# A change to a kernel

A Trainium2 kernel in Tile for eight cores. Each change is traced through the code before it is run; then its result is given, and at the end why.

## The inputs

From the reference program:

~~~python
kernel_name = 'mk_decoder_postln_d1_seqx_r8_3fd1f5'
~~~

The reference program's inputs, by name, type and shape, before any split over the cores:

~~~text
x: bfloat16 [16, 128, 128]
ctx_1024: bfloat16 [16, 128, 128]
L0_attn_w_qkv: bfloat16 [384, 128]
L0_attn_w_out: bfloat16 [128, 128]
L0_attn_b_out: bfloat16 [128]
L0_xattn_Wq: bfloat16 [128, 8]
L0_xattn_bq: bfloat16 [8]
L0_xattn_Wout: bfloat16 [128, 128]
L0_xattn_bout: bfloat16 [128]
L0_ffn_Wg: bfloat16 [128, 8]
L0_ffn_bg: bfloat16 [8]
L0_ffn_W1: bfloat16 [8, 128, 256]
L0_ffn_b1: bfloat16 [8, 256]
L0_ffn_W2: bfloat16 [8, 256, 128]
L0_ffn_b2: bfloat16 [8, 128]
L0_ffn_gamma: bfloat16 [128]
L0_ffn_beta: bfloat16 [128]
~~~

## The kernel

This version passes the check below. Lines that stand in the diff are not repeated here, as marked.

~~~python
import numpy as np
# ... lines 2 to 13 stand in the diff
def _tables():
    L = 128
    t = np.arange(L)
    f_of = np.concatenate([np.arange(65), np.arange(1, 64)])
    is_cos = np.arange(128) <= 64
    ang = 2 * np.pi * ((t[:, None] * f_of[None, :]) % L) / L
    c, s = np.cos(ang), np.sin(ang)
    f1 = np.where(is_cos[None, :], c, s)
    f2 = np.where(is_cos[None, :], s, c)
    ga = np.where(is_cos[None, :], c, -c)
    gb = s
    w = np.where((f_of == 0) | (f_of == 64), 1.0, 2.0)
    iw = (np.where(is_cos[None, :], c, -s) * w[None, :] / L / 128.0).T
# ... lines 27 to 52 stand in the diff
    out = outs[0]
    ins = {k: (v if isinstance(v, bass.AP) else v[:]) for k, v in ins.items()}
    dft_np, rope_np, cb_np = _tables()
    dft_d = nc.inline_tensor(dft_np, name="c_dft")
# ... lines 57 to 72 stand in the diff
        xwout = T([128, 128], BF, "xWout")
        wg = T([128, 8], BF, "wg")
# ... lines 75 to 286 stand in the diff
        nm = T([128, 1], F32, "nm")
# ... lines 288 to 336 stand in the diff
        S.activation(sh[:], sh[:], AF.Exp)
        V.tensor_tensor(mk[:], lg[:], mg[:, :, 1:2].to_broadcast([128, 2, 8]), op=ALU.is_ge)
        V.tensor_tensor(mk[:], mk[:], sh[:], op=ALU.mult)
        sg = T([128, 2], F32, "sg")
# ... lines 341 to 401 stand in the diff
~~~

## The check

Each version is built for the chip and then run in the instruction-level simulator with its race detector on. The run must end, and the outputs must be finite and agree with the reference within bounds. A version can fail by a data race, a semaphore race, a deadlock, NaN or inf, wrong values, a read of memory that it has not written, or a refusal by the build. The simulator fills memory that was never written with NaN and refuses most reads of bytes that still belong to an earlier tile. Tile gives a tile its slot at its first write; tiles of one tag take their slots in the order in which the code first writes them, while other ready work may be reordered; a deadlock over slots is found when the kernel is built.

## Change 1, to the kernel above

~~~diff
--- before.py
+++ after.py
@@ -2,12 +2,16 @@
 import ml_dtypes
 from concourse import mybir
 import concourse.bass as bass
+from concourse.libnrt import ArmIdentity
+from concourse.kernels.custom_comms.operand import get_peer_info
 BF = mybir.dt.bfloat16
 F32 = mybir.dt.float32
 AF = mybir.ActivationFunctionType
 ALU = mybir.AluOpType
 AX = mybir.AxisListType
+ET = mybir.EngineType
 G8 = [list(range(8))]
+PA = {a.logical: a.pa for a in (ArmIdentity(k, n=128) for k in range(128))}
 def input_shard_spec():
     m = ("core_a", "core_b", "hbm")
     return {"x": (m, None, None), "ctx_1024": (m, None, None)}
@@ -27,26 +31,24 @@
     ta = c.T
     tb = np.where(is_cos[None, :], s, -s).T
     f1w = f1 * w[None, :] / L
-    dft = np.concatenate([f1, f2, ga, gb, iw, ta, tb, f1w], axis=1).astype(np.float32)
+    pos = (2 * (np.arange(128)[:, None] % 64) + np.arange(2)[None, :])
+    f1p = f1[pos].reshape(128, 256)
+    f2p = f2[pos].reshape(128, 256)
+    dft = np.concatenate([ga, gb, f1, f2, f1p, f2p, f1w, iw, ta, tb], axis=1).astype(np.float32)
     inv = 1.0 / 10000.0 ** (np.arange(0, 8, 2, dtype=np.float32) / 8)
     fr = np.arange(128, dtype=np.float32)[:, None] * inv[None, :]
     co, si = np.cos(fr), np.sin(fr)
     e = np.arange(128)
-    cosT = co[:, e % 4].T
-    sinT = si[:, e % 4].T
-    sc = 8.0 ** -0.5
+    rope = np.concatenate([co[:, e % 4].T, si[:, e % 4].T], axis=1).astype(np.float32)
     mask = np.zeros((128, 4))
     for hh in range(4):
         mask[(e // 8) % 4 == hh, hh] = 1.0
-    rope = np.concatenate([cosT * sc, cosT, sinT * sc, sinT, mask], axis=1).astype(np.float32)
-    ident = np.eye(128)
-    J = np.eye(128) - 1.0 / 128
     perm = np.zeros((128, 128))
     for h in range(16):
         for d in range(4):
             perm[h * 8 + d + 4, h * 8 + d] = -1.0
             perm[h * 8 + d, h * 8 + d + 4] = 1.0
-    cb = np.concatenate([ident, J, perm], axis=1).astype(ml_dtypes.bfloat16)
+    cb = np.concatenate([np.eye(128), perm, np.eye(128) - 1.0 / 128, mask], axis=1).astype(ml_dtypes.bfloat16)
     return dft, rope, cb
 def kernel(tc, ins, outs):
     nc = tc.nc
@@ -57,16 +59,25 @@
     rope_d = nc.inline_tensor(rope_np, name="c_rope")
     cb_d = nc.inline_tensor(cb_np, name="c_cb")
     V, S, PE, GP = nc.vector, nc.scalar, nc.tensor, nc.gpsimd
-    with tc.sbuf_pool(name="sb", bufs=1) as sb, tc.psum_pool(name="ps", bufs=1) as ps:
+    with tc.sbuf_pool(name="sb", bufs=1) as sb, tc.psum_pool(name="ps", bufs=1) as ps, \
+            tc.manual_schedule(engines={ET.PE, ET.DVE, ET.Activation}):
         def T(shape, dt, name):
             return sb.tile(shape, dt, name=name)
-        def PS(shape, tag, bufs):
-            return ps.tile(shape, F32, name=tag, tag=tag, bufs=bufs)
+        def PS(tag, shape):
+            full = ps.tile([128, 1024] if tag == "big" else [128, 512], F32, name=tag, tag=tag,
+                           bufs=2 if tag in ("big", "pp") else 1)
+            n = int(np.prod(shape[1:]))
+            ap = full[0:shape[0], 0:n]
+            if len(shape) == 3:
+                ap = ap.rearrange("p (a b) -> p a b", b=shape[2])
+            elif len(shape) == 4:
+                ap = ap.rearrange("p (a b c) -> p a b c", b=shape[2], c=shape[3])
+            return ap
         xn = T([128, 2, 128], BF, "xn")
         wq = T([128, 3, 128], BF, "wqkv")
-        cb = T([128, 384], BF, "cb")
-        rope = T([128, 516], F32, "rope")
-        dft = T([128, 1024], F32, "dft")
+        cb = T([128, 388], BF, "cb")
+        rope = T([128, 2, 128], F32, "rope")
+        dft = T([128, 1536], F32, "dft")
         cx = T([128, 2, 128], BF, "cx")
         wo = T([128, 128], BF, "wo")
         smallw = T([128, 8], BF, "xWq")
@@ -75,212 +86,232 @@
         bcol = T([128, 2], BF, "bcol")
         bqb = T([128, 8], BF, "bqb")
         bgb = T([128, 8], BF, "bgb")
-        w1 = T([128, 8, 256], BF, "w1")
+        w1 = T([128, 2048], BF, "w1")
         w2 = T([128, 8, 2, 128], BF, "w2")
-        b1 = T([128, 8, 2], BF, "b1")
+        b1 = T([1, 2048], BF, "b1")
         b2 = T([8, 128], BF, "b2")
         gmb = T([128, 128], BF, "gmb")
         btb = T([128, 128], BF, "btb")
-        nc.sync.dma_start(out=xn[:], in_=ins["x"].rearrange("b s d -> s b d"))
-        nc.scalar.dma_start(out=wq[:], in_=ins["L0_attn_w_qkv"].rearrange("(c p) d -> p c d", p=128))
-        nc.gpsimd.dma_start(out=cb[:], in_=cb_d[:, :])
-        nc.sync.dma_start(out=rope[:], in_=rope_d[:, :])
-        nc.scalar.dma_start(out=cx[:], in_=ins["ctx_1024"].rearrange("b s d -> s b d"))
+        nc.sync.dma_start(out=cb[:], in_=cb_d[:, :])
+        nc.scalar.dma_start(out=xn[:], in_=ins["x"].rearrange("b (q j) d -> (b q) j d", j=2))
+        nc.sync.dma_start(out=wq[:], in_=ins["L0_attn_w_qkv"].rearrange("(c p) d -> p c d", p=128))
+        nc.scalar.dma_start(out=rope[:].rearrange("p k s -> p (k s)"), in_=rope_d[:, :])
+        nc.sync.dma_start(out=cx[:], in_=ins["ctx_1024"].rearrange("b s d -> s b d"))
         nc.sync.dma_start(out=wo[:], in_=ins["L0_attn_w_out"])
+        nc.sync.dma_start(out=dft[:, 0:512], in_=dft_d[:, 0:512])
+        nc.sync.dma_start(out=w1[:].rearrange("p (e f) -> p e f", e=8), in_=ins["L0_ffn_W1"].rearrange("e d f -> d e f"))
+        nc.sync.dma_start(out=dft[:, 512:1536], in_=dft_d[:, 512:1536])
+        nc.sync.dma_start(out=w2[:].rearrange("p e c d -> p e (c d)"),
+                          in_=ins["L0_ffn_W2"].rearrange("e (p c) d -> p e (c d)", c=2))
         nc.gpsimd.dma_start(out=smallw[:], in_=ins["L0_xattn_Wq"])
         nc.gpsimd.dma_start(out=bqb[:], in_=ins["L0_xattn_bq"].unsqueeze(0).to_broadcast([128, 8]))
         nc.gpsimd.dma_start(out=bcol[:, 0:1], in_=ins["L0_attn_b_out"].unsqueeze(1))
+        nc.gpsimd.dma_start(out=b1[:], in_=ins["L0_ffn_b1"].rearrange("e f -> (e f)").unsqueeze(0))
+        nc.gpsimd.dma_start(out=xwout[:], in_=ins["L0_xattn_Wout"])
+        nc.gpsimd.dma_start(out=wg[:], in_=ins["L0_ffn_Wg"])
         nc.gpsimd.dma_start(out=bcol[:, 1:2], in_=ins["L0_xattn_bout"].unsqueeze(1))
-        nc.sync.dma_start(out=dft[:], in_=dft_d[:, :])
-        nc.gpsimd.dma_start(out=wg[:], in_=ins["L0_ffn_Wg"])
-        nc.gpsimd.dma_start(out=xwout[:], in_=ins["L0_xattn_Wout"])
         nc.gpsimd.dma_start(out=bgb[:], in_=ins["L0_ffn_bg"].unsqueeze(0).to_broadcast([128, 8]))
-        nc.sync.dma_start(out=w1[:], in_=ins["L0_ffn_W1"].rearrange("e d f -> d e f"))
-        nc.sync.dma_start(out=w2[:].rearrange("p e c d -> p e (c d)"),
-                          in_=ins["L0_ffn_W2"].rearrange("e (p c) d -> p e (c d)", c=2))
-        nc.gpsimd.dma_start(out=b1[:], in_=ins["L0_ffn_b1"].rearrange("e (p c) -> p e c", c=2))
         nc.gpsimd.dma_start(out=b2[:], in_=ins["L0_ffn_b2"])
         nc.gpsimd.dma_start(out=gmb[:], in_=ins["L0_ffn_gamma"].unsqueeze(0).to_broadcast([128, 128]))
         nc.gpsimd.dma_start(out=btb[:], in_=ins["L0_ffn_beta"].unsqueeze(0).to_broadcast([128, 128]))
-        ident, J, perm = cb[:, 0:128], cb[:, 128:256], cb[:, 256:384]
-        F1, F2, GA, GB, IW, TA, TB, F1W = (dft[:, i * 128:(i + 1) * 128] for i in range(8))
-        cosqk = rope[:, 0:256].rearrange("p (k s) -> p k s", k=2)
-        sinqk = rope[:, 256:512].rearrange("p (k s) -> p k s", k=2)
-        hmask = rope[:, 512:516]
+        ident, perm, J, hmask = cb[:, 0:128], cb[:, 128:256], cb[:, 256:384], cb[:, 384:388]
+        GA, GB, F1, F2 = (dft[:, i * 128:(i + 1) * 128] for i in range(4))
+        FP = [dft[:, 512 + i * 256:768 + i * 256].rearrange("p (j f) -> p j f", j=2) for i in range(2)]
+        F1W, IW, TA, TB = (dft[:, 1024 + i * 128:1152 + i * 128] for i in range(4))
+        zt = T([128, 512], BF, "zt")
+        V.memset(zt[:], 0.0)
         eps = T([128, 1], F32, "eps")
         V.memset(eps[:], 1e-5)
+        nm128 = T([128, 128], BF, "nm128")
+        V.memset(nm128[:], -1.0 / 128)
+        orow = T([1, 128], BF, "orow")
+        V.memset(orow[:], 1.0 / 128)
         vaug = T([128, 2, 16, 9], BF, "vaug")
         V.memset(vaug[:], 1.0)
         S.preload_act_table_set("natural_log_exp_and_others")
+        warm = PS("O", [128, 512])
+        def spin(n, w=512):
+            for _ in range(n):
+                PE.matmul(warm[:, 0:w], lhsT=zt[:, 0:128], rhs=zt[:, 0:w], start=True, stop=True, skip_group_check=True)
         def rstd_of(out_ap, var_ap):
             tmp = T([128, 2], F32, f"lnv{rstd_of.n}")
             rstd_of.n += 1
-            S.activation(tmp[:], var_ap, AF.Ln, bias=eps[:])
-            S.activation(out_ap, tmp[:], AF.Exp, scale=-0.5)
+            tmp = tmp[:, 0:var_ap.free_size()]
+            S.activation(tmp, var_ap, AF.Ln, bias=eps[:])
+            S.activation(out_ap, tmp, AF.Exp, scale=-0.5)
         rstd_of.n = 0
+        def slots(t):
+            return t.rearrange("e (p j) -> e j p", j=2)
+        spin(4)
         xT = T([128, 256], BF, "xT")
-        p = PS([128, 256], "pp", 2)
+        p = PS("Y", [128, 2, 128])
+        for j in range(2):
+            PE.matmul(p[:, j, :], lhsT=xn[:, j, :], rhs=ident, start=True, stop=True)
+        V.tensor_copy(slots(xT[:]), p)
+        spin(4, 128)
+        wT = T([128, 5, 128], BF, "wT")
+        p = PS("big", [128, 5, 128])
+        for i, (c, r) in enumerate([(0, ident), (1, ident), (0, perm), (1, perm), (2, ident)]):
+            PE.matmul(p[:, i, :], lhsT=wq[:, c, :], rhs=r, start=True, stop=True)
+        S.copy(wT[:, 0:2, :], p[:, 0:2, :])
+        V.tensor_copy(wT[:, 2:4, :], p[:, 2:4, :])
+        S.copy(wT[:, 4, :], p[:, 4, :])
+        hm4 = T([128, 4, 128], BF, "hm4")
+        GP.tensor_copy(hm4[:], hmask.unsqueeze(2).to_broadcast([128, 4, 128]))
+        spin(4, 128)
+        pq = []
         for b in range(2):
-            PE.matmul(p[:, b * 128:(b + 1) * 128], lhsT=xn[:, b, :], rhs=ident, start=True, stop=True)
-        V.tensor_copy(xT[:], p[:])
-        wT = T([128, 5, 128], BF, "wT")
-        p = PS([128, 512], "S", 2)
-        for i, (c, r) in enumerate([(0, ident), (1, ident), (0, perm), (1, perm)]):
-            PE.matmul(p[:, i * 128:(i + 1) * 128], lhsT=wq[:, c, :], rhs=r, start=True, stop=True)
-        S.copy(wT[:, 0:4, :].rearrange("p c e -> p (c e)"), p[:])
-        p = PS([128, 128], "pp", 2)
-        PE.matmul(p[:], lhsT=wq[:, 2, :], rhs=ident, start=True, stop=True)
-        S.copy(wT[:, 4, :], p[:])
-        pq = PS([128, 2, 256], "ST", 2)
-        pr = PS([128, 2, 256], "ST", 2)
-        for i in range(2):
-            PE.matmul(pq[:, i, :], lhsT=wT[:, i, :], rhs=xT[:], start=True, stop=True)
-        for i in range(2):
-            PE.matmul(pr[:, i, :], lhsT=wT[:, 2 + i, :], rhs=xT[:], start=True, stop=True)
+            q = PS("pp", [128, 4, 128])
+            for i in range(4):
+                PE.matmul(q[:, i, :], lhsT=wT[:, i, :], rhs=xT[:, b * 128:(b + 1) * 128], start=True, stop=True)
+            pq.append(q)
+        pvp = PS("Y", [128, 2, 16, 8])
+        for b in range(2):
+            PE.matmul(pvp[:, b], lhsT=xT[:, b * 128:(b + 1) * 128], rhs=wT[:, 4, :], start=True, stop=True)
+        S.copy(vaug[:, :, :, 0:8], pvp)
         t1 = T([128, 2, 2, 128], F32, "t1")
         t2 = T([128, 2, 2, 128], F32, "t2")
-        qk = T([128, 2, 256], BF, "qk")
-        cosB = cosqk.unsqueeze(2).to_broadcast([128, 2, 2, 128])
-        sinB = sinqk.unsqueeze(2).to_broadcast([128, 2, 2, 128])
-        V.tensor_tensor(t1[:], pq[:].rearrange("p k (b s) -> p k b s", b=2), cosB, op=ALU.mult)
-        V.tensor_tensor(t2[:], pr[:].rearrange("p k (b s) -> p k b s", b=2), sinB, op=ALU.mult)
-        V.tensor_tensor(qk[:].rearrange("p k f -> p (k f)"), t1[:].rearrange("p k b s -> p (k b s)"),
-                        t2[:].rearrange("p k b s -> p (k b s)"), op=ALU.add)
-        qm = T([128, 4, 256], BF, "qm")
-        km = T([128, 4, 256], BF, "km")
-        for hh in range(4):
-            V.tensor_scalar(qm[:, hh, :], qk[:, 0, :], hmask[:, hh:hh + 1], None, op0=ALU.mult)
-            GP.tensor_scalar(km[:, hh, :], qk[:, 1, :], hmask[:, hh:hh + 1], None, op0=ALU.mult)
-        p = PS([128, 256], "pp", 2)
-        for b in range(2):
-            PE.matmul(p[:, b * 128:(b + 1) * 128], lhsT=xT[:, b * 128:(b + 1) * 128], rhs=wT[:, 4, :], start=True, stop=True)
-        S.copy(vaug[:, :, :, 0:8], p[:].rearrange("p (b h d) -> p b h d", b=2, h=16))
-        smf = T([128, 8], F32, "smf")
+        qk = T([128, 2, 2, 128], BF, "qk")
+        qm = T([128, 2, 4, 128], BF, "qm")
+        def rope_b(b):
+            cosB = rope[:, 0:1, :].to_broadcast([128, 2, 128])
+            sinB = rope[:, 1:2, :].to_broadcast([128, 2, 128])
+            V.tensor_tensor(t1[:, b], pq[b][:, 0:2, :], cosB, op=ALU.mult)
+            V.tensor_tensor(t2[:, b], pq[b][:, 2:4, :], sinB, op=ALU.mult)
+            V.tensor_tensor(qk[:, b], t1[:, b], t2[:, b], op=ALU.add)
+            V.tensor_tensor(qm[:, b], qk[:, b, 0:1, :].to_broadcast([128, 4, 128]), hm4[:], op=ALU.mult)
+        pT = T([128, 2, 4, 512], BF, "pT")
+        po = PS("O", [128, 2, 16, 9])
+        on = T([128, 2, 128], BF, "on")
+        rl = T([128, 2, 16], F32, "rl")
+        oT = T([128, 256], BF, "oT")
+        def scores(b, gp):
+            q = PS("big", [128, 2, 512])
+            for gg in range(2):
+                r = slice(64 * gp + 32 * gg, 64 * gp + 32 * gg + 32)
+                PE.matmul(q[:, gg, :], lhsT=qk[r, b, 1, :], rhs=qm[r, b], start=True, stop=True)
+            S.activation(pT[:, b, 2 * gp:2 * gp + 2, :], q, AF.Exp, scale=float(8.0 ** -0.5))
+        def pv_(b, gp):
+            for hh in range(8):
+                h = 8 * gp + hh
+                PE.matmul(po[:, b, h, :], lhsT=pT[:, b, h // 4, (h % 4) * 128:(h % 4 + 1) * 128], rhs=vaug[:, b, h, :],
+                          start=True, stop=True)
+        def norm(b):
+            V.reciprocal(rl[:, b], po[:, b, :, 8])
+            V.tensor_tensor(on[:, b, :].rearrange("p (h d) -> p h d", d=8), po[:, b, :, 0:8],
+                            rl[:, b].unsqueeze(2).to_broadcast([128, 16, 8]), op=ALU.mult)
+            p = PS("pp", [128, 128])
+            PE.matmul(p, lhsT=on[:, b, :], rhs=ident, start=True, stop=True)
+            V.tensor_copy(oT[:, b * 128:(b + 1) * 128], p)
+        rope_b(0)
+        scores(0, 0)
+        scores(0, 1)
+        rope_b(1)
         rhsX = T([128, 136], BF, "rhsX")
         wlo = T([128, 8], BF, "wlo")
         rhsO = T([128, 136], BF, "rhsO")
-        woc = T([128, 136], BF, "woc")
-        V.tensor_copy(rhsX[:, 0:128], J)
-        p = PS([128, 8], "pp", 2)
-        PE.matmul(p[:], lhsT=J, rhs=smallw[:], start=True, stop=True)
-        V.tensor_copy(rhsX[:, 128:136], p[:])
-        V.tensor_tensor(wlo[:], p[:], rhsX[:, 128:136], op=ALU.subtract)
-        p = PS([128, 136], "pp", 2)
-        PE.matmul(p[:], lhsT=wo[:], rhs=rhsX[:], start=True, stop=True)
-        S.copy(rhsO[:], p[:])
+        GP.tensor_copy(rhsX[:, 0:128], J)
+        p = PS("pp", [128, 8])
+        PE.matmul(p, lhsT=J, rhs=smallw[:], start=True, stop=True)
+        V.tensor_copy(rhsX[:, 128:136], p)
+        V.tensor_tensor(wlo[:], p, rhsX[:, 128:136], op=ALU.subtract)
+        pv_(0, 0)
+        scores(1, 0)
+        pv_(0, 1)
+        scores(1, 1)
+        p = PS("pp", [128, 136])
+        PE.matmul(p, lhsT=wo[:], rhs=rhsX[:], start=True, stop=True)
+        V.tensor_copy(rhsO[:], p)
         cT = T([128, 256], BF, "cT")
-        p = PS([128, 256], "pp", 2)
+        p = PS("pp", [128, 256])
         for b in range(2):
             PE.matmul(p[:, b * 128:(b + 1) * 128], lhsT=cx[:, b, :], rhs=ident, start=True, stop=True)
-        S.copy(cT[:], p[:])
+        V.tensor_copy(cT[:], p)
+        norm(0)
         kv = T([128, 2, 8], F32, "kv")
-        p = PS([128, 16], "pp", 2)
+        p = PS("pp", [128, 2, 8])
         for b in range(2):
-            PE.matmul(p[:, b * 8:(b + 1) * 8], lhsT=cT[:, b * 128:(b + 1) * 128], rhs=smallw[:], start=True, stop=True)
-        V.tensor_tensor(kv[:], p[:].rearrange("p (b d) -> p b d", b=2), bqb[:].unsqueeze(1).to_broadcast([128, 2, 8]), op=ALU.add)
-        kvf = kv[:].rearrange("p b d -> p (b d)")
-        p = PS([128, 64], "pp", 2)
+            PE.matmul(p[:, b, :], lhsT=cT[:, b * 128:(b + 1) * 128], rhs=smallw[:], start=True, stop=True)
+        V.tensor_tensor(kv[:], p, bqb[:].unsqueeze(1).to_broadcast([128, 2, 8]), op=ALU.add)
+        py = PS("Y", [128, 2, 136])
+        for j in range(2):
+            xs = slots(xT[:])[:, j, :]
+            PE.matmul(py[:, j, :], lhsT=xs, rhs=rhsX[:], start=(j == 0), stop=False, skip_group_check=True)
+            PE.matmul(py[:, j, 128:136], lhsT=xs, rhs=wlo[:], start=False, stop=False, skip_group_check=True)
+            PE.matmul(py[:, j, :], lhsT=bcol[:, 0:1].to_broadcast([128, 128]), rhs=rhsX[:], start=False, stop=False, skip_group_check=True)
+        p = PS("pp", [128, 4, 16])
         for i, m in enumerate([GA, GB, F1, F2]):
-            PE.matmul(p[:, i * 16:(i + 1) * 16], lhsT=m, rhs=kvf, start=True, stop=True)
-        KV = T([128, 64], F32, "KV")
-        V.tensor_copy(KV[:], p[:])
-        xwf = T([128, 128], F32, "xwf")
-        V.tensor_copy(xwf[:], xwout[:])
-        p = PS([128, 128], "pp", 2)
-        PE.matmul(p[:], lhsT=xwf[:], rhs=F1W, start=True, stop=True)
-        woT = T([128, 128], BF, "woT")
-        S.copy(woT[:], p[:])
-        rhsG = T([128, 136], BF, "rhsG")
-        idG = T([128, 136], F32, "idG")
-        V.tensor_copy(rhsG[:, 0:128], J)
-        V.tensor_copy(idG[:, 0:128], ident)
-        V.tensor_copy(idG[:, 128:136], wg[:])
-        p = PS([128, 8], "pp", 2)
-        PE.matmul(p[:], lhsT=J, rhs=wg[:], start=True, stop=True)
-        V.tensor_copy(rhsG[:, 128:136], p[:])
-        p = PS([128, 136], "pp", 2)
-        PE.matmul(p[:], lhsT=woT[:], rhs=rhsG[:], start=True, stop=True)
-        S.copy(woc[:], p[:])
-        negm = T([128, 2, 16], BF, "negm")
-        pT = T([128, 2, 4, 512], BF, "pT")
-        po = PS([128, 2, 16, 9], "O", 1)
-        for b in range(2):
-            bs = slice(b * 128, (b + 1) * 128)
-            for g in range(4):
-                r = slice(32 * g, 32 * g + 32)
-                p = PS([128, 512], "S", 2)
-                PE.matmul(p[:], lhsT=qk[r, 0, bs], rhs=km[r, :, bs], start=True, stop=True)
-                V.tensor_reduce(negm[:, b, 4 * g:4 * g + 4], p[:].rearrange("p (h k) -> p h k", h=4),
-                                axis=AX.X, op=ALU.max, negate=True)
-                q = PS([128, 512], "ST", 2)
-                PE.matmul(q[:], lhsT=qk[r, 1, bs], rhs=qm[r, :, bs], start=True, stop=False)
-                for hh in range(4):
-                    h = 4 * g + hh
-                    PE.matmul(q[:, hh * 128:(hh + 1) * 128], lhsT=negm[:, b, h:h + 1].to_broadcast([128, 128]),
-                              rhs=ident, start=False, stop=(hh == 3))
-                S.activation(pT[:, b, g, :], q[:], AF.Exp)
-                for hh in range(4):
-                    h = 4 * g + hh
-                    PE.matmul(po[:, b, h, :], lhsT=pT[:, b, g, hh * 128:(hh + 1) * 128], rhs=vaug[:, b, h, :],
-                              start=True, stop=True)
-        rl = T([128, 2, 16], F32, "rl")
-        V.reciprocal(rl[:], po[:, :, :, 8])
-        on = T([128, 2, 128], BF, "on")
-        V.tensor_tensor(on[:].rearrange("p b (h d) -> p (b h) d", d=8), po[:, :, :, 0:8].rearrange("p b h d -> p (b h) d"),
-                        rl[:].rearrange("p b h -> p (b h)").unsqueeze(2).to_broadcast([128, 32, 8]), op=ALU.mult)
-        p = PS([128, 256], "pp", 2)
-        for b in range(2):
-            PE.matmul(p[:, b * 128:(b + 1) * 128], lhsT=on[:, b, :], rhs=ident, start=True, stop=True)
-        oT = T([128, 256], BF, "oT")
-        V.tensor_copy(oT[:], p[:])
+            PE.matmul(p[:, i, :], lhsT=m, rhs=kv[:].rearrange("p b d -> p (b d)"), start=True, stop=True)
+        KK = T([128, 32], F32, "KK")
+        VV = T([128, 2, 2, 2, 4], F32, "VV")
+        V.tensor_copy(KK[:].rearrange("p (i c) -> p i c", i=2), p[:, 0:2, :])
+        V.tensor_copy(VV[:].rearrange("p i j b v -> p i j (b v)"), p[:, 2:4, :].rearrange("p i (b v j) -> p i j (b v)", b=2, j=2))
+        pv_(1, 0)
+        w1b = T([128, 2048], BF, "w1b")
+        def bias_rows(i):
+            p = PS("pp", [128, 512])
+            cs = slice(i * 512, i * 512 + 512)
+            PE.matmul(p, lhsT=nm128[:], rhs=w1[:, cs], start=True, stop=False)
+            PE.matmul(p, lhsT=orow[:], rhs=b1[:, cs], start=False, stop=True)
+            return p, cs
+        p, cs = bias_rows(0)
+        V.tensor_tensor(w1b[:, cs], p, w1[:, cs], op=ALU.add)
+        pv_(1, 1)
+        norm(1)
+        isq = float(128.0 ** -0.5)
         var1 = T([128, 2], F32, "var1")
         rs1 = T([128, 2], F32, "rs1")
         junk = T([128, 128], BF, "junk")
-        py = PS([128, 2, 136], "Y", 1)
+        st6 = T([128, 6], F32, "st6")
+        mv1 = T([128, 2], F32, "mv1")
+        for j in range(2):
+            PE.matmul(py[:, j, :], lhsT=slots(oT[:])[:, j, :], rhs=rhsO[:], start=False, stop=(j == 1), skip_group_check=True)
+        S.activation(junk[:], py[:, 0, 0:128], AF.Square, scale=isq, accum_out=var1[:, 0:1])
+        V.bn_stats(st6[:], py[:, 1, 0:128])
+        V.bn_aggr(mv1[:], st6[:])
+        rs1 = T([128, 2], F32, "rs1")
+        rstd_of(rs1[:, 0:1], var1[:, 0:1])
+        rstd_of(rs1[:, 1:2], mv1[:, 1:2])
+        qv = T([128, 2, 8], F32, "qv")
+        for j in range(2):
+            V.scalar_tensor_tensor(qv[:, j, :], in0=py[:, j, 128:136], scalar=rs1[:, j:j + 1], in1=bqb[:], op0=ALU.mult, op1=ALU.add)
+        p = PS("pp", [128, 2, 2, 8])
         for b in range(2):
-            bs = slice(b * 128, (b + 1) * 128)
-            PE.matmul(py[:, b, :], lhsT=xT[:, bs], rhs=rhsX[:], start=(b == 0), stop=False, skip_group_check=True)
-            PE.matmul(py[:, b, 128:136], lhsT=xT[:, bs], rhs=wlo[:], start=False, stop=False, skip_group_check=True)
-            PE.matmul(py[:, b, :], lhsT=bcol[:, 0:1].to_broadcast([128, 128]), rhs=rhsX[:], start=False, stop=False, skip_group_check=True)
-        for b in range(2):
-            bs = slice(b * 128, (b + 1) * 128)
-            PE.matmul(py[:, b, :], lhsT=oT[:, bs], rhs=rhsO[:], start=False, stop=True, skip_group_check=True)
-        isq = float(128.0 ** -0.5)
-        for b in range(2):
-            S.activation(junk[:], py[:, b, 0:128], AF.Square, scale=isq, accum_out=var1[:, b:b + 1])
-        rstd_of(rs1[:], var1[:])
-        qv = T([128, 2, 8], F32, "qv")
-        x1 = T([128, 2, 128], F32, "x1")
-        for b in range(2):
-            V.scalar_tensor_tensor(qv[:, b, :], in0=py[:, b, 128:136], scalar=rs1[:, b:b + 1], in1=bqb[:], op0=ALU.mult, op1=ALU.add)
-        p = PS([128, 32], "pp", 2)
-        for i, m in enumerate([F1, F2]):
-            PE.matmul(p[:, i * 16:(i + 1) * 16], lhsT=m, rhs=qv[:].rearrange("p b d -> p (b d)"), start=True, stop=True)
+            hs = slice(64 * b, 64 * b + 64)
+            for i in range(2):
+                for j in range(2):
+                    PE.matmul(p[:, i, b, :], lhsT=FP[i][hs, j, :], rhs=qv[hs, j, :], start=(j == 0), stop=(j == 1))
         pj = T([128, 32], F32, "pj")
         pv = T([128, 1], F32, "pv")
         pall = T([128, 8], F32, "pall")
-        V.tensor_tensor_reduce(out=pj[:], in0=p[:], in1=KV[:, 0:32], scale=1.0, scalar=0.0, op0=ALU.mult, op1=ALU.add, accum_out=pv[:])
+        V.tensor_tensor_reduce(out=pj[:], in0=p.rearrange("p i b d -> p (i b d)"), in1=KK[:], scale=1.0, scalar=0.0, op0=ALU.mult, op1=ALU.add, accum_out=pv[:])
         with tc.collective(replica_groups=G8, shared_outs=[pall[:]], sems=1) as cc:
             (recv,) = cc.sems
             inc = cc.remote_dma_broadcast_einops(pall[:], pv[:], remote_sem=recv, repeat="R p f -> S p (R f)")
             cc.wait_inc(recv, inc, acquire=[pall[:]])
-        for b in range(2):
-            V.tensor_scalar(x1[:, b, :], py[:, b, 0:128], rs1[:, b:b + 1], None, op0=ALU.mult)
-        idf = idG[:, 0:128]
-        x1T = T([128, 256], F32, "x1T")
-        p = PS([128, 256], "S", 2)
-        for b in range(2):
-            PE.matmul(p[:, b * 128:(b + 1) * 128], lhsT=x1[:, b, :], rhs=idf, start=True, stop=True)
-        S.copy(x1T[:], p[:])
-        py2 = PS([128, 2, 136], "Y", 1)
-        for b in range(2):
-            PE.matmul(py2[:, b, :], lhsT=x1T[:, b * 128:(b + 1) * 128], rhs=idG[:], start=(b == 0), stop=False, skip_group_check=True)
-        for b in range(2):
-            PE.matmul(py2[:, b, :], lhsT=bcol[:, 1:2].to_broadcast([128, 128]), rhs=rhsG[:], start=False, stop=False, skip_group_check=True)
+        x1 = T([128, 2, 128], F32, "x1")
+        idG = T([128, 136], F32, "idG")
+        rhsG = T([128, 136], BF, "rhsG")
+        GP.tensor_copy(idG[:, 0:128], ident)
+        GP.tensor_copy(idG[:, 128:136], wg[:])
+        GP.tensor_copy(rhsG[:, 0:128], J)
+        xwf = T([128, 128], F32, "xwf")
+        GP.tensor_copy(xwf[:], xwout[:])
+        V.tensor_scalar(x1[:, 0, :], py[:, 0, 0:128], rs1[:, 0:1], None, op0=ALU.mult)
+        S.mul(x1[:, 1, :], py[:, 1, 0:128], rs1[:, 1:2])
         psum1 = T([128, 1], F32, "psum1")
         V.reduce_sum(psum1[:], pall[:], axis=AX.X)
-        pc = PS([128, 128], "pp", 2)
-        PE.matmul(pc[:], lhsT=psum1[:].to_broadcast([128, 128]), rhs=IW, start=True, stop=True)
+        woT = T([128, 128], BF, "woT")
+        p = PS("pp", [128, 128])
+        PE.matmul(p, lhsT=xwf[:], rhs=F1W, start=True, stop=True)
+        S.copy(woT[:], p)
+        x1T = T([128, 256], F32, "x1T")
+        p = PS("pp", [128, 2, 128])
+        for j in range(2):
+            PE.matmul(p[:, j, :], lhsT=x1[:, j, :], rhs=idG[:, 0:128], start=True, stop=True)
+        S.copy(x1T[:].rearrange("p (j s) -> p j s", j=2), p)
+        pc = PS("big", [128, 128])
+        PE.matmul(pc, lhsT=psum1[:].to_broadcast([128, 128]), rhs=IW, start=True, stop=True)
         m8 = T([128, 8], F32, "m8")
         m8b = T([128, 8], F32, "m8b")
         c2 = T([128, 128], F32, "c2")
@@ -288,49 +319,72 @@
         ew = T([128, 128], F32, "ew")
         wv = T([128, 128], F32, "wv")
         ws = T([128, 1], F32, "ws")
-        V.max(m8[:], pc[:])
-        GP.tensor_scalar(nm[:], m8[:, 0:1], -1.0, None, op0=ALU.mult)
-        S.activation(ew[:], pc[:], AF.Exp, bias=nm[:])
-        V.match_replace(c2[:], in_to_replace=m8[:], in_values=pc[:], imm_value=-1e30)
-        V.max(m8b[:], c2[:])
-        V.scalar_tensor_tensor(wv[:], in0=pc[:], scalar=m8b[:, 2:3], in1=ew[:], op0=ALU.is_ge, op1=ALU.mult, accum_out=ws[:])
         rw = T([128, 1], F32, "rw")
-        V.reciprocal(rw[:], ws[:])
         ab = T([128, 2], F32, "ab")
         tj = T([128, 128], F32, "tj")
-        V.tensor_tensor_reduce(out=tj[:], in0=wv[:], in1=TA, scale=rw[:], scalar=0.0, op0=ALU.mult, op1=ALU.add, accum_out=ab[:, 0:1])
         tj2 = T([128, 128], F32, "tj2")
-        V.tensor_tensor_reduce(out=tj2[:], in0=wv[:], in1=TB, scale=rw[:], scalar=0.0, op0=ALU.mult, op1=ALU.add, accum_out=ab[:, 1:2])
         ra = T([128, 16], F32, "ra")
-        rr = T([128, 2, 16, 8], BF, "rr")
-        V.tensor_scalar(ra[:], KV[:, 32:48], ab[:, 0:1], None, op0=ALU.mult)
         rs = T([128, 16], F32, "rsm")
-        V.scalar_tensor_tensor(rs[:], in0=KV[:, 48:64], scalar=ab[:, 1:2], in1=ra[:], op0=ALU.mult, op1=ALU.add)
-        V.tensor_copy(rr[:], rs[:].rearrange("p (b d) -> p b d", b=2).unsqueeze(2).to_broadcast([128, 2, 16, 8]))
-        for b in range(2):
-            PE.matmul(py2[:, b, :], lhsT=rr[:, b, :, :].rearrange("p r d -> p (r d)"), rhs=woc[:], start=False, stop=True, skip_group_check=True)
-        var2 = T([128, 2], F32, "var2")
+        rr = T([128, 4, 16, 4], BF, "rr")
+        V.max(m8[:], pc)
+        S.mul(nm[:], m8[:, 0:1], -1.0)
+        V.match_replace(c2[:], in_to_replace=m8[:], in_values=pc, imm_value=-1e30)
+        S.activation(ew[:], pc, AF.Exp, bias=nm[:])
+        V.max(m8b[:], c2[:])
+        V.scalar_tensor_tensor(wv[:], in0=pc, scalar=m8b[:, 2:3], in1=ew[:], op0=ALU.is_ge, op1=ALU.mult, accum_out=ws[:])
+        V.tensor_tensor_reduce(out=tj[:], in0=wv[:], in1=TA, scale=1.0, scalar=0.0, op0=ALU.mult, op1=ALU.add, accum_out=ab[:, 0:1])
+        V.tensor_tensor_reduce(out=tj2[:], in0=wv[:], in1=TB, scale=1.0, scalar=0.0, op0=ALU.mult, op1=ALU.add, accum_out=ab[:, 1:2])
+        V.reciprocal(rw[:], ws[:])
+        VVf = VV[:].rearrange("p i j b v -> p i (j b v)")
+        V.tensor_scalar(ra[:], VVf[:, 0, :], ab[:, 0:1], None, op0=ALU.mult)
+        V.scalar_tensor_tensor(rs[:], in0=VVf[:, 1, :], scalar=ab[:, 1:2], in1=ra[:], op0=ALU.mult, op1=ALU.add)
+        V.tensor_scalar(rr[:], rs[:].rearrange("p (c v) -> p c v", v=4).unsqueeze(2).to_broadcast([128, 4, 16, 4]), rw[:], None, op0=ALU.mult)
+        p = PS("pp", [128, 8])
+        PE.matmul(p, lhsT=J, rhs=wg[:], start=True, stop=True)
+        S.copy(rhsG[:, 128:136], p)
+        py2 = PS("Y", [128, 2, 136])
+        for j in range(2):
+            PE.matmul(py2[:, j, :], lhsT=x1T[:, j * 128:(j + 1) * 128], rhs=idG[:], start=(j == 0), stop=False, skip_group_check=True)
+        woc = T([128, 136], BF, "woc")
+        p = PS("pp", [128, 136])
+        PE.matmul(p, lhsT=woT[:], rhs=rhsG[:], start=True, stop=True)
+        S.copy(woc[:], p)
+        for j in range(2):
+            PE.matmul(py2[:, j, :], lhsT=bcol[:, 1:2].to_broadcast([128, 128]), rhs=rhsG[:], start=False, stop=False, skip_group_check=True)
+        c1 = T([128, 3, 512], BF, "c1")
+        for i in range(1, 4):
+            p, cs = bias_rows(i)
+            S.copy(c1[:, i - 1, :], p)
+            GP.tensor_tensor(w1b[:, cs], c1[:, i - 1, :], w1[:, cs], op=ALU.add)
+        warm = PS("O", [128, 512])
+        spin(4)
+        for j in range(2):
+            PE.matmul(py2[:, j, :], lhsT=rr[:, 2 * j:2 * j + 2].rearrange("p b u v -> p (b u v)"), rhs=woc[:], start=False, stop=(j == 1), skip_group_check=True)
+        var2 = T([128, 1], F32, "var2")
+        mv2 = T([128, 2], F32, "mv2")
+        st6b = T([128, 6], F32, "st6b")
         rs2 = T([128, 2], F32, "rs2")
-        for b in range(2):
-            S.activation(junk[:], py2[:, b, 0:128], AF.Square, scale=isq, accum_out=var2[:, b:b + 1])
-        rstd_of(rs2[:], var2[:])
+        S.activation(junk[:], py2[:, 0, 0:128], AF.Square, scale=isq, accum_out=var2[:])
+        V.bn_stats(st6b[:], py2[:, 1, 0:128])
+        V.bn_aggr(mv2[:], st6b[:])
+        rstd_of(rs2[:, 0:1], var2[:])
+        rstd_of(rs2[:, 1:2], mv2[:, 1:2])
+        spin(4)
         x2 = T([128, 2, 128], F32, "x2")
         x2b = T([128, 2, 128], BF, "x2b")
         lg = T([128, 2, 8], F32, "lg")
-        for b in range(2):
-            S.mul(x2b[:, b, :], py2[:, b, 0:128], rs2[:, b:b + 1])
-        for b in range(2):
-            V.scalar_tensor_tensor(lg[:, b, :], in0=py2[:, b, 128:136], scalar=rs2[:, b:b + 1], in1=bgb[:], op0=ALU.mult, op1=ALU.add)
-        for b in range(2):
-            V.tensor_scalar(x2[:, b, :], py2[:, b, 0:128], rs2[:, b:b + 1], None, op0=ALU.mult)
         x2T = T([128, 256], BF, "x2T")
-        p = PS([128, 256], "pp", 2)
-        for b in range(2):
-            PE.matmul(p[:, b * 128:(b + 1) * 128], lhsT=x2b[:, b, :], rhs=ident, start=True, stop=True)
-        V.tensor_copy(x2T[:], p[:])
+        V.tensor_scalar(x2b[:, 0, :], py2[:, 0, 0:128], rs2[:, 0:1], 1.0, op0=ALU.mult, op1=ALU.add)
+        S.activation(x2b[:, 1, :], py2[:, 1, 0:128], AF.Identity, scale=rs2[:, 1:2], bias=1.0)
+        p = PS("pp", [128, 2, 128])
+        for j in range(2):
+            PE.matmul(p[:, j, :], lhsT=x2b[:, j, :], rhs=ident, start=True, stop=True)
+        for j in range(2):
+            V.scalar_tensor_tensor(lg[:, j, :], in0=py2[:, j, 128:136], scalar=rs2[:, j:j + 1], in1=bgb[:], op0=ALU.mult, op1=ALU.add)
+        S.copy(x2T[:].rearrange("p (j s) -> p j s", j=2), p)
         mg = T([128, 2, 8], F32, "mg")
-        for b in range(2):
-            V.max(mg[:, b, :], lg[:, b, :])
+        for j in range(2):
+            V.max(mg[:, j, :], lg[:, j, :])
         sh = T([128, 2, 8], F32, "sh")
         mk = T([128, 2, 8], F32, "mk")
         V.tensor_tensor(sh[:], lg[:], mg[:, :, 0:1].to_broadcast([128, 2, 8]), op=ALU.subtract)
@@ -341,61 +395,112 @@
         V.reduce_sum(sg[:], mk[:], axis=AX.X)
         V.reciprocal(sg[:], sg[:])
         gt = T([128, 2, 8], F32, "gt")
+        gtb = T([128, 2, 8], BF, "gtb")
         V.tensor_tensor(gt[:], mk[:], sg[:].unsqueeze(2).to_broadcast([128, 2, 8]), op=ALU.mult)
-        gtb = T([128, 2, 8], BF, "gtb")
         V.tensor_copy(gtb[:], gt[:])
-        p = PS([8, 256], "pp", 2)
-        for b in range(2):
-            PE.matmul(p[:, b * 128:(b + 1) * 128], lhsT=gtb[:, b, :], rhs=ident, start=True, stop=True)
-        gT = T([8, 256], BF, "gT")
-        S.copy(gT[:], p[:])
-        pb = PS([128, 2, 128], "pp", 2)
-        for b in range(2):
-            PE.matmul(pb[:, b, :], lhsT=gT[:, b * 128:(b + 1) * 128], rhs=b2[:], start=True, stop=True)
+        ht = T([128, 8, 2, 256], BF, "ht")
+        pr = T([128, 3, 2, 2, 128], BF, "pr")
         acc = T([128, 2, 128], F32, "acc")
-        V.tensor_tensor(acc[:], pb[:], x2[:], op=ALU.add)
-        ht = T([128, 8, 2, 256], BF, "ht")
-        w1v = w1[:].rearrange("d e (f c) -> d e c f", c=2)
-        for e in range(8):
-            ph = PS([128, 2, 256], "S", 2) if e % 2 == 0 else PS([128, 2, 256], "ST", 2)
+        w1v = w1b[:].rearrange("d (e f c) -> d e c f", e=8, c=2)
+        pa = PS("O", [128, 2, 128])
+        def hid(e, ph):
             for c in range(2):
                 PE.matmul(ph[:, c, :], lhsT=w1v[:, e, c, :], rhs=x2T[:], start=True, stop=True)
-            S.activation(ht[:, e, 0, :], ph[:, 0, :], AF.Relu, bias=b1[:, e, 0:1])
-            if e % 2:
-                S.activation(ht[:, e, 1, :], ph[:, 1, :], AF.Relu, bias=b1[:, e, 1:2])
-            else:
-                V.tensor_scalar(ht[:, e, 1, :], ph[:, 1, :], b1[:, e, 1:2], 0.0, op0=ALU.add, op1=ALU.max)
-            pz = PS([128, 2, 128], "pp", 2)
-            for b in range(2):
+        def outp(e, pz):
+            for j in range(2):
                 for c in range(2):
-                    PE.matmul(pz[:, b, :], lhsT=ht[:, e, c, b * 128:(b + 1) * 128], rhs=w2[:, e, c, :], start=(c == 0), stop=(c == 1))
-            for b in range(2):
-                V.scalar_tensor_tensor(acc[:, b, :], in0=pz[:, b, :], scalar=gt[:, b, e:e + 1], in1=acc[:, b, :], op0=ALU.mult, op1=ALU.add)
-        def ln_stats(src, nm_):
-            st = T([128, 2, 6], F32, nm_ + "st")
-            mv = T([128, 2, 2], F32, nm_ + "mv")
-            r = T([128, 2], F32, nm_ + "r")
-            for b in range(2):
-                V.bn_stats(st[:, b, :], src[:, b, :])
-            for b in range(2):
-                V.bn_aggr(mv[:, b, :], st[:, b, :])
-            rstd_of(r[:], mv[:, :, 1])
-            return mv, r
+                    PE.matmul(pz[:, j, :], lhsT=ht[:, e, c, j * 128:(j + 1) * 128], rhs=w2[:, e, c, :], start=(c == 0), stop=(c == 1))
+        def pair_hid(i):
+            ph = PS("big", [128, 2, 512]).rearrange("p e (c s) -> p e c s", c=2)
+            hid(2 * i, ph[:, 0])
+            hid(2 * i + 1, ph[:, 1])
+            return ph
+        def pair_out(i):
+            pz = PS("pp", [128, 2, 2, 128])
+            outp(2 * i, pz[:, 0])
+            outp(2 * i + 1, pz[:, 1])
+            return pz
+        def gated(i, pz):
+            V.tensor_tensor(pr[:, i].rearrange("p e j d -> p (e j) d"), pz.rearrange("p e j d -> p (e j) d"),
+                            gt2[:, 4 * i:4 * i + 4].unsqueeze(2).to_broadcast([128, 4, 128]), op=ALU.mult)
+        def gsum(i):
+            for e in range(2):
+                PE.matmul(pa.rearrange("p j d -> p (j d)"), lhsT=ident, rhs=pr[:, i, e].rearrange("p j d -> p (j d)"),
+                          start=False, stop=(i == 2 and e == 1), skip_group_check=True)
+        def relu2(i, ph):
+            S.activation(ht[:, 2 * i:2 * i + 2], ph, AF.Relu)
+        gt2 = T([128, 16], F32, "gt2")
+        V.tensor_copy(gt2[:].rearrange("p (e j) -> p j e", j=2), gt[:])
+        ph = pair_hid(0)
+        S.activation(ht[:, 0], ph[:, 0], AF.Relu)
+        V.tensor_scalar(ht[:, 1], ph[:, 1], 0.0, None, op0=ALU.max)
+        ph = pair_hid(1)
+        relu2(1, ph)
+        p = PS("Y", [8, 256])
+        for j in range(2):
+            PE.matmul(p[:, j * 128:(j + 1) * 128], lhsT=gtb[:, j, :], rhs=ident, start=True, stop=True)
+        gT = T([8, 256], BF, "gT")
+        V.tensor_copy(gT[:], p)
+        pz = pair_out(0)
+        gated(0, pz)
+        ph = pair_hid(2)
+        relu2(2, ph)
+        for j in range(2):
+            PE.matmul(pa[:, j, :], lhsT=gT[:, j * 128:(j + 1) * 128], rhs=b2[:], start=(j == 0), stop=False, skip_group_check=True)
+        pz = pair_out(1)
+        gated(1, pz)
+        gsum(0)
+        ph = pair_hid(3)
+        for e in range(2):
+            S.activation(ht[:, 6 + e], ph[:, e], AF.Relu)
+        pz = pair_out(2)
+        gated(2, pz)
+        gsum(1)
+        pzs = [PS("Y", [128, 2, 128]), PS("pp", [128, 2, 128])]
+        outp(6, pzs[0])
+        gsum(2)
+        outp(7, pzs[1])
+        for j in range(2):
+            GP.tensor_scalar(x2[:, j, :], x2b[:, j, :], 1.0, None, op0=ALU.subtract)
+        V.tensor_tensor(acc[:], pa, x2[:], op=ALU.add)
+        for j in range(2):
+            for e in range(2):
+                V.scalar_tensor_tensor(acc[:, j, :], in0=pzs[e][:, j, :], scalar=gt[:, j, 6 + e:7 + e], in1=acc[:, j, :], op0=ALU.mult, op1=ALU.add)
         xb = T([128, 2, 128], F32, "xb")
         GP.tensor_tensor(xb[:], x2[:], btb[:].unsqueeze(1).to_broadcast([128, 2, 128]), op=ALU.add)
-        mv3, r3 = ln_stats(acc, "l3")
+        st = T([128, 4, 6], F32, "st")
+        mv = T([128, 4, 2], F32, "mv")
+        r34 = T([128, 4], F32, "r34")
+        tg = T([128, 2, 128], F32, "tg")
         z3 = T([128, 2, 128], F32, "z3")
-        for b in range(2):
-            V.tensor_scalar(z3[:, b, :], acc[:, b, :], mv3[:, b, 0:1], r3[:, b:b + 1], op0=ALU.subtract, op1=ALU.mult)
-        V.tensor_tensor(z3[:], z3[:], gmb[:].unsqueeze(1).to_broadcast([128, 2, 128]), op=ALU.mult)
-        V.tensor_tensor(z3[:], z3[:], xb[:], op=ALU.add)
-        mv4, r4 = ln_stats(z3, "l4")
         fin = T([128, 2, 128], BF, "fin")
-        for b in range(2):
-            V.tensor_scalar(fin[:, b, :], z3[:, b, :], mv4[:, b, 0:1], r4[:, b:b + 1], op0=ALU.subtract, op1=ALU.mult)
+        def stats(k, src):
+            V.bn_stats(st[:, k, :], src)
+            V.bn_aggr(mv[:, k, :], st[:, k, :])
+            rstd_of(r34[:, k:k + 1], mv[:, k, 1:2])
+        for j in range(2):
+            stats(j, acc[:, j, :])
+        for j in range(2):
+            V.scalar_tensor_tensor(tg[:, j, :], in0=acc[:, j, :], scalar=mv[:, j, 0:1], in1=gmb[:], op0=ALU.subtract, op1=ALU.mult)
+        for j in range(2):
+            V.scalar_tensor_tensor(z3[:, j, :], in0=tg[:, j, :], scalar=r34[:, j:j + 1], in1=xb[:, j, :], op0=ALU.mult, op1=ALU.add)
+            stats(2 + j, z3[:, j, :])
+        for j in range(2):
+            V.tensor_scalar(fin[:, j, :], z3[:, j, :], mv[:, 2 + j, 0:1], r34[:, 2 + j:3 + j], op0=ALU.subtract, op1=ALU.mult)
         every = T([128, 8, 2, 128], BF, "every")
+        ov = out.rearrange("(r b) (q j) d -> (b q) r j d", b=2, j=2)
         with tc.collective(replica_groups=G8, shared_outs=[every[:]], sems=1) as cc:
             (recv,) = cc.sems
-            inc = cc.remote_dma_broadcast_einops(every[:], fin[:], remote_sem=recv, repeat="R p b f -> S p R b f")
-            cc.wait_inc(recv, inc, acquire=[every[:]])
-        nc.sync.dma_start(out=out.rearrange("(r b) s d -> s r b d", b=2), in_=every[:])
+            for arm in tc.SwitchCoreId([ET.Pool, ET.SP], n=128):
+                rank = arm.logical % 8
+                base = arm.logical - rank
+                infos = {r: get_peer_info(PA[base + r], PA[base]) for r in range(1, 8)}
+                if rank == 0:
+                    cc.wait_entry_barrier(synchronizes=[every[:]])
+                    cc.wait_inc(recv, sum(bin(i.peer_dma_mask).count("1") for i in infos.values()), acquire=[every[:]])
+                    nc.sync.dma_start(out=ov[:, 0, :, :], in_=fin[:])
+                    nc.sync.dma_start(out=ov[:, 1:8, :, :], in_=every[:, 1:8, :, :])
+                else:
+                    pi = infos[rank]
+                    cc.remote_dma(every[:, rank, :, :], fin[:], remote_sem=recv, pid=pi.peer_pid,
+                                  routing_id=pi.peer_routing_id, dma_engine_mask=pi.peer_dma_mask)
~~~

### Trace

1. The diff, in order.
   - Imports: `ArmIdentity`, `get_peer_info`, the map `PA`.
   - `_tables`: `dft` grows to 1536 columns, `rope` to 256, and `cb` to 388 with the mask inside.
   - Pools: PE, DVE and Activation follow written order. `PS` makes tags "big" (2 x 4 KiB), "pp" (2 x 2 KiB), "Y" and "O" (2 KiB each).
   - Loads: `xn` becomes token pairs; `w1` and `b1` become flat.
   - Attention: no max subtraction; two score groups per "big" tile; one `po` in "O".
   - First norm: `py` by slot j, mixed ACT/DVE statistics, `FP` matmuls on 64-row halves.
   - Filter, `VV`, `rr`: split by j.
   - FFN: the bias is folded into `w1b`; `x2b` carries +1; `pa` accumulates in "O".
   - Tail: reordered norms; only rank 0 gathers and stores.

2. PSUM total: 2x2 + 2x1 + 1 + 1 = 8 banks per partition, exactly the 8 available. The 640 columns of the `wT` tile put indices 0 to 3 in the first bank and 4 in the second, so no 128-column output straddles a bank.

3. Do tables and slices agree? `ga, gb, f1, f2` fill 0:512; `f1p` is 512:768 and `f2p` 768:1024; `f1w, iw, ta, tb` run from 1024 to 1536. `FP` and `F1W, IW, TA, TB` slice the same ranges. For `pos`, partition 0 gives tokens 0, 1; partition 63 gives 126, 127; partition 64 gives 0, 1 again. Partition p of `xn` is b*64+q, and column 2p+j of `xT` is b*128+2q+j. The order is consistent.

4. Does `VV`/`rr` keep the token order? Column d = 2v+j of each batch goes to (j, b, v). Output partition b*64+4u+v in slot j is token 8u+2v+j, that is, repeat u and d = 2v+j. This equals the old `rr` layout.

5. Is the folded bias right? `bias_rows` forms -colsum/128 + b1/128, and `w1b` adds `w1`. With the sum of x2 over d equal to zero and `x2b` = x2+1, the product is x2·w1 + colsum - colsum + b1. The path is centred: `x1` comes through `rhsX` and `rhsO`, the other terms through `rhsG` and `woc`. Rounding remains in bf16. The values close, with some tolerance spent.

6. Slots under written order. "O": `warm` is written by the early spins, then `po`, then the second `warm`, then `pa` after the last `spin(4)`. PE writes them in that order, and `po` is last read in `norm(1)` before the second `warm`. "Y": `xT` tile, `pvp`, `py`, `py2`, `gT` tile, `pzs[0]`; each has its last reads written earlier. `py` ends with the `x1` scaling, before `py2`. "pp": both `pq` tiles are held until `rope_b(1)`, and the next pp matmul follows it. No circle appears. The repeated `rs1` tile leaves its first copy unwritten, so that copy takes no slot.

7. Do accumulations keep their bits? `py` starts only at j=0, which clears the bank; j=1 then overwrites and later writes add. `pa` does the same before `gsum(0)`. The Trainium skill's PSUM page states that clearing covers the whole 2 KiB bank and that `last_mm` has no observable effect, so `stop=(j == 1)` does not spoil the j=0 half.

8. Score row tiles. `scores(0, 0)` uses rows 0:32 into `q[:, 0, :]` and rows 32:64 into `q[:, 1, :]`. Each output has 512 fp32 columns, so the two row tiles write different banks. At gp=1 rows 64:96 and 96:128 are separated likewise. A slot returns only after the Exp has read it.

9. The same question for the `FP` matmuls: does each row tile own a bank? The lines are `p = PS("pp", [128, 2, 2, 8])`, `hs = slice(64 * b, 64 * b + 64)` and `PE.matmul(p[:, i, b, :], lhsT=FP[i][hs, j, :], rhs=qv[hs, j, :], ...)`. `p` has 32 fp32 columns, 128 bytes of one bank.
   First trips, b=0: rows 0:64 write columns 0:8 twice, then 16:24 twice. At b=1, rows 64:128 write columns 8:16 twice, then 24:32 twice. All outputs cover partitions 0 to 127, hence every quadrant of that bank.
   At the turn, (b=0, i=1, j=1) on rows 0:64 is followed directly by (b=1, i=0, j=0) on rows 64:128. The row groups are disjoint.

10. Does anything order that pair? Both are on PE, so only queue order stands between them. No read, no full-height matmul and no semaphore lies between; `pv` consumes `p` only after all eight. The Trainium skill's PSUM page says that different row tiles may not access one PSUM bank at the same time and that software must keep them apart, with a collision measured at four or more fp32 columns. Here there are eight. Tile's bank tracking leaves two TensorE instructions in queue order and does not cover different row tiles. The TensorE page lets disjoint row groups overlap, with starts a few ns apart. The suspicion stands.

11. Other PE neighbours. `orow` has one row, after the 128-row `nm128` in the same bank; the row groups overlap, so the two do not run as separate tiles. The `gT` matmuls use the same 8 rows. `pv_` is full height.

12. Engines on one bank. `S.copy` and `V.tensor_copy` share the `wT` bank, and `AF.Square` and `bn_stats` share `py`; these are different engines, and Tile serializes them. GpSimd touches only SBUF in `hm4`, `rhsX`, `w1b`, `x2` and `xb`.

13. Final gather. Ranks 1 to 7 write `every[:, rank]`; rank 0 waits for the summed mask bits, reads `every[:, 1:8]`, and sends its own part from `fin`, so `every[:, 0]` is never read. `ov` merges b and q because 64*256 equals 16384. No printed line says whether the other cores' outputs are compared.

14. Weighing. Layouts, slots, folded bias and gather close on the printed lines. What remains is the pair in step 10: two row tiles, one bank, nothing but queue order. It comes before the first collective, and so before any doubt about the tail. The forecast is a PSUM bank conflict, with real uncertainty over whether the two small fp32 matmuls are taken to overlap.

Verdict before the run: it fails with a data race (chance of passing: 45 in 100).

### Result

The version failed with a data race.

~~~text
concourse.bass_interp.WorkerRaceCondition: Worker process crashed during simulation: 1 (exit code 1), 2 (exit code 1), 3 (exit code 1), 4 (exit code 1), 5 (exit code 1), 6 (exit code 1), 7 (exit code 1), 8 (exit code 1)
Worker 1 raised bass_rust.PsumBankConflict: PSUM bank conflict (core 0): PE WRITE(pp_334) and the earlier PE WRITE(pp_334) both use PSUM bank 6, partitions 0-31, and nothing orders them: the earlier instruction is PE instruction #182 and engine PE is only synchronized with PE instructions through #178. PSUM collision: two Tensor Engine matmuls from different row tiles (stationary operands at SBUF partitions 0 and 64, tiling mode 64x128) write the same PSUM bank quadrant (partitions 0-127 and 0-127) without ordering. The PE array runs different row tiles of one tiling mode concurrently; on trn2 [cut]
Prior Instruction I-338 :  PE Matmult out=[dt.float32@pp_334_set+16:[[512, 128], [1, 8]]] in=[dt.float32@qv_331_set+8:[[16, 64], [1, 8]], dt.float32@dft_106_set+896:[[1536, 64], [1, 128]]] start_tensor_calc=False stop_tensor_calc=True tile_size=(64, 128) tile_position=(0, 0)  layer=timed_kernel
Current Instruction I-339 :  PE Matmult out=[dt.float32@pp_334_set+8:[[512, 128], [1, 8]]] in=[dt.float32@qv_331_set+1024:[[16, 64], [1, 8]], dt.float32@dft_106_set+98816:[[1536, 64], [1, 128]]] start_tensor_calc=True stop_tensor_calc=False tile_size=(64, 128) tile_position=(64, 0)  layer=timed_kernel
Prior Instruction Traceback:
File "kernel.py", line 283, in kernel
PE.matmul(p[:, i, b, :], lhsT=FP[i][hs, j, :], rhs=qv[hs, j, :], start=(j == 0), stop=(j == 1))
Current Instruction Traceback:
File "kernel.py", line 283, in kernel
~~~

## Trying a fix

Steps 9 and 10 already found this fault. The message ties it to `pp_334` in bank 6: PE #182 (I-338, tile_position (0, 0), offset +16) and I-339 (tile_position (64, 0), offset +8) both write there, with PE synchronized only through #178. Each `b` half needs its own bank.

~~~diff
--- before.py
+++ after.py
@@ -245,5 +245,5 @@
         KK = T([128, 32], F32, "KK")
         VV = T([128, 2, 2, 2, 4], F32, "VV")
-        V.tensor_copy(KK[:].rearrange("p (i c) -> p i c", i=2), p[:, 0:2, :])
+        V.tensor_copy(KK[:].rearrange("p (b i d) -> p i b d", b=2, i=2), p[:, 0:2, :].rearrange("p i (b d) -> p i b d", b=2))
         V.tensor_copy(VV[:].rearrange("p i j b v -> p i j (b v)"), p[:, 2:4, :].rearrange("p i (b v j) -> p i j (b v)", b=2, j=2))
         pv_(1, 0)
@@ -276,14 +276,14 @@
         for j in range(2):
             V.scalar_tensor_tensor(qv[:, j, :], in0=py[:, j, 128:136], scalar=rs1[:, j:j + 1], in1=bqb[:], op0=ALU.mult, op1=ALU.add)
-        p = PS("pp", [128, 2, 2, 8])
+        p = PS("big", [128, 1024])[:, 496:528].rearrange("p (b i d) -> p b i d", b=2, i=2)
         for b in range(2):
             hs = slice(64 * b, 64 * b + 64)
             for i in range(2):
                 for j in range(2):
-                    PE.matmul(p[:, i, b, :], lhsT=FP[i][hs, j, :], rhs=qv[hs, j, :], start=(j == 0), stop=(j == 1))
+                    PE.matmul(p[:, b, i, :], lhsT=FP[i][hs, j, :], rhs=qv[hs, j, :], start=(j == 0), stop=(j == 1))
         pj = T([128, 32], F32, "pj")
         pv = T([128, 1], F32, "pv")
         pall = T([128, 8], F32, "pall")
-        V.tensor_tensor_reduce(out=pj[:], in0=p.rearrange("p i b d -> p (i b d)"), in1=KK[:], scale=1.0, scalar=0.0, op0=ALU.mult, op1=ALU.add, accum_out=pv[:])
+        V.tensor_tensor_reduce(out=pj[:], in0=p.rearrange("p b i d -> p (b i d)"), in1=KK[:], scale=1.0, scalar=0.0, op0=ALU.mult, op1=ALU.add, accum_out=pv[:])
         with tc.collective(replica_groups=G8, shared_outs=[pall[:]], sems=1) as cc:
             (recv,) = cc.sems
~~~

Columns 496:512 of a "big" tile end its first bank and 512:528 open its second, so rows 0:64 and 64:128 no longer share a bank, while the reduce still reads 32 contiguous columns. `KK` takes the same (b, i, d) order. PSUM stays at 8 banks, and both older "big" slots are released by an Exp written earlier. The read over the bank boundary is new, and the gather and the +1 rounding in `x2b` have not yet been reached; a pass is likelier than not. Chance of passing: 75 in 100.

The patched version passed the check.

The run confirms that the two row tiles, given separate banks, pass; it was not run on a chip. The patch cures the fault and keeps the 64-row halves. The cost is PSUM space: 32 columns now hold a two-bank "big" slot instead of a one-bank "pp" slot. "Each `b` half needs its own bank" is stricter than the rule: an order that makes the second row tile wait for the first would also do. "The read over the bank boundary is new" holds only for this reduce: the Exp in `scores` already reads both banks. The printed code shows no other place to mend.

## Why change 1 failed

The deciding rule, in the Trainium skill's PSUM page and in the message: different row tiles of one tiling mode may not write one bank quadrant unordered, even at disjoint columns, and queue order on PE does not order them. Before the change the `F1` and `F2` matmuls took all 128 rows of `qv`, so there was one row tile. A chip would be harmed: the page measured error 1004 at four or more columns per matmul, and these have eight.

The trace in hindsight. Steps 9 and 10 decided it, and both hold. Two small slips stand elsewhere, and neither bears on the fault: step 1 lists `rope` under "grows", but it shrinks from 516 columns to 256, and step 6 holds both `pq` tiles until `rope_b(1)`, although `pq[0]` is last read in `rope_b(0)`. Step 14's doubt, whether the two small fp32 matmuls are taken to overlap, is settled for the checker; the chip was not run. Step 13 left open whether the other cores' outputs are compared; the patched version passed with the gather untouched. The trace named no second fault, and none showed.

To carry over. When matmuls use different row tiles, for instance after a contraction is split over partition ranges, check that no two of them in one tiling mode write one PSUM bank quadrant unless something beyond queue order makes one wait for the other. Disjoint columns do not keep them apart; a bank for each row tile does.
